# A change to a kernel

A Trainium2 kernel in raw Bass. Each change is traced through the code before it is run; then its result is given, and at the end why.

## The inputs

The reference program's inputs, by name, type and shape:

~~~text
x: float32 [6250, 256]
src: int32 [106250]
dst: int32 [106250]
edge_attr_256: float32 [106250, 256]
L0_gnn_W1: float32 [256, 256]
L0_gnn_b1: float32 [256]
L0_gnn_W2: float32 [256, 256]
L0_gnn_b2: float32 [256]
L0_mix_wq: float32 [256, 256]
L0_mix_bq: float32 [256]
L0_mix_wk: float32 [256, 256]
L0_mix_bk: float32 [256]
L0_mix_wv: float32 [256, 256]
L0_mix_bv: float32 [256]
L0_mix_wo: float32 [256, 256]
L0_mix_bo: float32 [256]
L0_ffn_Wr: float32 [256, 8]
L0_ffn_br: float32 [8]
L0_ffn_W1: float32 [8, 256, 512]
L0_ffn_b1: float32 [8, 512]
L0_ffn_W2: float32 [8, 512, 256]
L0_ffn_b2: float32 [8, 256]
L0_ffn_gamma: float32 [256]
L0_ffn_beta: float32 [256]
~~~

## The kernel

This version passes the check below. Parts that the changes do not touch are left out, as marked.

~~~python
import numpy as np
import concourse.bass as bass
from concourse import mybir
from contextlib import ExitStack
F32 = mybir.dt.float32
F32R = mybir.dt.float32r
I32 = mybir.dt.int32
U32 = mybir.dt.uint32
ALU = mybir.AluOpType
ACT = mybir.ActivationFunctionType
AX = mybir.AxisListType
N = 6250
D = 256
KC = D // 128
NE = 106250
TOK = 125
NT = N // TOK
BLK = 2 * TOK
NB = N // BLK
# ... lines 20 to 23 left out
EPS = 1e-5
SLOPE = 0.015
GRP, NG = 256, 4
SUP = GRP * NG
NSUP = -(-NE // SUP)
# ... lines 29 to 31 left out
GWIN = 32
SHIFT = 60
WIN = 160
PAD = 38
AGW = SHIFT * (NSUP - 1) + WIN
PW = SHIFT + WIN
assert NSUP % 2 == 0 and AGW >= PAD + N and N % BLK == 0
# ... lines 39 to 44 stand in the diff
    return not isinstance(b, int) or 0 <= b < n
def run_steps(eng, step, first, low, doubles, end):
    for k in range(first, low):
        step(k, k % 2)
    with eng.Fori(0, doubles) as i:
        for p in range(2):
            step(2 * i + (low + p), (low + p) % 2)
    for k in range(low + 2 * doubles, end):
        step(k, k % 2)
def three_products(pe, out, a, b, first, last):
    (ah, al), (bh, bl) = a, b
    pe.matmul(out, ah, bh, start=first, stop=False)
    pe.matmul(out, ah, bl, start=False, stop=False)
    return pe.matmul(out, al, bh, start=False, stop=last)
# ... lines 59 to 61 left out
def _build(nc, a, out, ctx):
    def sb(name, shape, dt=F32, stack=None):
        return (stack or ctx).enter_context(nc.sbuf_tensor(name, shape, dt))
    def sem(name, stack=None):
        return ctx.enter_context(nc.semaphore(name))
    ps = ctx.enter_context(nc.psum_tensor("ps", [128, 8, 512], F32))
    def bank(i, n=1):
        return ps[:, i:i + n, :].rearrange("p b n -> p (b n)")
    x = sb("x", [TOK, NT, D])
    mv = sb("mv", [TOK, NT, 2])
    rstd = sb("rstd", [TOK, NT, 1])
    half3 = sb("half3", [TOK, 1])
    nv, nh, ny, nw = (sb(n, [TOK, 2, 2, 1]) for n in ("nv", "nh", "ny", "nw"))
    ni = sb("ni", [TOK, 2, 2, 1], I32)
    mvs = sb("mvs", [TOK, 2, 2, 2])
    ident = sb("ident", [128, 128])
    ones = sb("ones", [128, 128])
    flag = sb("flag", [1, 1], I32)
    mean_t = sb("mean_t", [128, KC])
    agg_stack = ctx.enter_context(ExitStack())
    aggT = sb("aggT", [128, KC, AGW], F32, agg_stack)
    dstf = sb("dstf", [128, NSUP, 8], F32, agg_stack)
    edge_stack = ExitStack()
    ring = sb("ring", [128, 4, NG, 2 * D], F32, edge_stack)
# ... lines 86 to 90 left out
    rows = sb("rows", [128, 2, 2, D], F32, edge_stack)
    first_x = [sem(f"first_x{c}") for c in range(4)]
    x_in = [sem(f"x_in{c}") for c in range(2)]
    edges_in = [sem(f"edges_in{c}") for c in range(4)]
    edges_used = sem("edges_used")
    oh1_ready, oh2_ready = sem("oh1_ready"), sem("oh2_ready")
    rows_ps, rows_ready = sem("rows_ps"), sem("rows_ready")
    win_ps, agg_added = sem("win_ps"), sem("agg_added")
    consts = sem("consts")
    zeroed = sem("zeroed")
    EARLY = 5
    dst_in = sem("dst_in")
    dst_ready = sem("dst_ready")
# ... lines 104 to 119 left out
    def onehot1(dve, u, par):
        if due(2 * u - 2):
            dve.wait_ge(edges_used, 2 * u - 2)
        dve.tensor_tensor(
            oh1[:, par],
            rel[:, bass.ds(2 * u, 2), :].rearrange("p s c -> p (s c)").unsqueeze(2).to_broadcast([128, 16, GWIN]),
            iota[:, 0:GWIN].unsqueeze(1).to_broadcast([128, 16, GWIN]), ALU.is_equal).then_inc(oh1_ready, 1)
    def onehot2(dve, u, par):
        if due(u - 1):
            dve.wait_ge(win_ps, u - 1)
        dve.tensor_tensor(
            oh2[:, par],
            rowrel[:, bass.ds(2 * u, 2)].unsqueeze(2).to_broadcast([128, 2, WIN]),
            iota[:, 0:WIN].unsqueeze(1).to_broadcast([128, 2, WIN]), ALU.is_equal).then_inc(oh2_ready, 1)
# ... lines 134 to 145 left out
    def rows_out(act, u, par):
# ... lines 147 to 149 left out
        act.activation(rows[:, par], psR[:, :, :], ACT.Copy).then_inc(rows_ready, 1)
    def sum_windows(pe, u, par, follows):
# ... lines 152 to 156 left out
        for h in range(2):
            for f in range(KC):
                last = pe.matmul(psW[:, f, SHIFT * h:SHIFT * h + WIN], rows[:, par, h, 128 * f:128 * f + 128],
                                 oh2[:, par, h, :], start=(h == 0 and f == 0), stop=(h == 1 and f == 1),
                                 skip_group_check=True)
        last.then_inc(win_ps, 1)
    def add_window(dve, u, par):
# ... lines 164 to 166 left out
        if isinstance(u, int) and u in (0, EARLY):
            dve.wait_ge(zeroed, 1 if u == 0 else 2)
        w = aggT[:, :, bass.ds(2 * SHIFT * u, PW)]
        dve.tensor_tensor(w, w, psW[:, :, 0:PW], ALU.add).then_inc(agg_added, 1)
    root_seed, root_step = sem("root_seed"), sem("root_step")
    def root_of(par):
        return nv[:, par], nh[:, par], ni[:, par], ny[:, par], nw[:, par]
    def seed_root(dve, var, tiles_of, done):
        v, h, i, y, _ = tiles_of
        dve.tensor_scalar(v, var, EPS, None, ALU.add).then_inc(root_seed, 1)
        dve.tensor_scalar(h, var, EPS, -0.5, ALU.add, ALU.mult).then_inc(root_seed, 1)
        dve.wait_ge(root_seed, 4 * done + 1)
        dve.tensor_scalar(i, v.bitcast(I32), 1, None, ALU.logical_shift_right).then_inc(root_seed, 1)
        dve.wait_ge(root_seed, 4 * done + 3)
        dve.tensor_scalar(y.bitcast(I32), i, -1.0, MAGIC, ALU.mult, ALU.add).then_inc(root_seed, 1)
    def newton_root(pool, tiles_of, done):
        _, h, _, y, w = tiles_of
        pool.wait_ge(root_seed, 4 * done + 4)
        c = ROOT_OPS * done
        for it in range(ROOT_STEPS):
            if it:
                pool.wait_ge(root_step, c)
            pool.tensor_tensor(w, y, y, ALU.mult).then_inc(root_step, 1)
            pool.wait_ge(root_step, c + 1)
            pool.tensor_tensor(w, w, h, ALU.mult).then_inc(root_step, 1)
            pool.wait_ge(root_step, c + 2)
            pool.tensor_tensor(w, w, half3[:].unsqueeze(1).to_broadcast(w.shape), ALU.add).then_inc(root_step, 1)
            pool.wait_ge(root_step, c + 3)
            pool.tensor_tensor(y, y, w, ALU.mult).then_inc(root_step, 1)
            c = c + 4
# ... lines 197 to 216 left out
    def scratch(t, dims, shape, dt):
        flat = t[:].rearrange(dims).bitcast(dt)[:, 0:NSUP * shape]
# ... lines 219 to 230 left out
    w_in = [sem("w_in_kv"), sem("w_in_qo"), sem("b_in")]
    w_split, w_rest = sem("w_split"), sem("w_rest")
    stats, dchk = sem("stats"), sem("dchk")
    mask_ready = sem("mask_ready")
    bn1_ready, mv1_ready = sem("bn1_ready"), sem("mv1_ready")
    flag_ps, flag_set = sem("flag_ps"), sem("flag_set")
    xn_ready, xt_ps, xh_ready, xl_ready = sem("xn_ready"), sem("xt_ps"), sem("xh_ready"), sem("xl_ready")
    kv_ps, kvt_ready, ek_ready, kf_ready = (sem(n) for n in ("kv_ps", "kvt_ready", "ek_ready", "kf_ready"))
    kv_summed, kvm_f, kvm_h, kvm_l = sem("kv_summed"), sem("kvm_f"), sem("kvm_h"), sem("kvm_l")
# ... lines 240 to 244 left out
    with nc.Block() as block:
        @block.sync
        def _(sp):
            def load_x(b, par):
                if due(b - 5):
                    sp.wait_ge(bn1_ready, b - 1)
                sp.dma_start(x[:, bass.ds(2 * b, 2), :], xv[:, bass.ds(2 * b, 2), :]).then_inc(
# ... lines 252 to 268 left out
        def _(act):
# ... lines 270 to 275 left out
            act.activation(wkv[0][:], wraw[:].rearrange("p c a n -> p c (a n)"), ACT.Copy).then_inc(w_split, 1)
            def step(k, kp):
                if live(k + 1):
# ... lines 279 to 281 left out
                    act.activation(xt[0][:, 1 - kp], psT[:, :, :], ACT.Copy).then_inc(xh_ready, 1)
# ... lines 283 to 295 left out
                if isinstance(k, int) and k == 23:
                    act.wait_ge(w_in[1], 32)
                    act.activation(wq[0][:], wraw[:, :, 0, :], ACT.Copy).then_inc(w_split, 1)
                    act.activation(wo[0][:], wraw[:, :, 1, :], ACT.Copy).then_inc(w_split, 1)
# ... lines 300 to 303 left out
            act.activation(kvm[0][:], kvf, ACT.Copy).then_inc(kvm_h, 1)
        @block.gpsimd
        def _(pool):
# ... lines 307 to 321 left out
            pool.memset(aggT[:, :, 0:early], 0.0).then_inc(zeroed, 1)
# ... lines 323 to 325 left out
            def step(k, kp):
                newton_root(pool, root_of(kp), k + 4)
                if isinstance(k, int) and k == -3:
                    pool.memset(aggT[:, :, early:], 0.0).then_inc(zeroed, 1)
# ... lines 330 to 336 left out
            pool.wait_ge(kf_ready, NT)
# ... lines 338 to 342 left out
        def _(dve):
            def normalize(b, par):
                dve.wait_ge(root_step, ROOT_OPS * (b + 1))
# ... lines 346 to 353 left out
            def step(k, kp):
# ... lines 355 to 371 left out
                if live(k + 1):
                    dve.wait_ge(xh_ready, k + 2)
                    dve.tensor_tensor(xt[1][:, 1 - kp], psT[:, :, :], xt[0][:, 1 - kp].bitcast(F32),
                                      ALU.subtract).then_inc(xl_ready, 1)
# ... lines 376 to 381 left out
                if isinstance(k, int) and k == -2:
                    dve.wait_ge(w_split, 1)
                    dve.tensor_tensor(wkv[1][:], wraw[:].rearrange("p c a n -> p c (a n)"), wkv[0][:].bitcast(F32),
                                      ALU.subtract).then_inc(w_rest, 1)
                    dve.wait_ge(w_in[2], 48)
                    dve.wait_ge(consts, 5)
                if live(k - 1):
                    for t in range(2):
# ... lines 390 to 393 left out
                        dve.scalar_tensor_tensor(kf[:, 1 - kp, t, :], ek[:, t, :], 1.0, rk[:, t, :],
                                                 ALU.min, ALU.add).then_inc(kf_ready, 1)
                if live(k):
                    for t in range(2):
# ... lines 398 to 400 left out
                        dve.tensor_tensor(kvt[:, kp, t, :, 0:128], psKV[t][0:TOK, :].rearrange("p (a n) -> p a n", a=4),
                                          bkv[:], ALU.add).then_inc(kvt_ready, 1)
                if isinstance(k, int) and k == 1:
                    dve.wait_ge(flag_ps, 1)
                    dve.tensor_copy(flag[:], bank(7)[0:1, 0:1]).then_inc(flag_set, 1)
                    dve.wait_ge(dst_ready, 7)
                if isinstance(k, int) and k == 24:
                    dve.wait_ge(w_split, 3)
                    dve.tensor_tensor(wq[1][:], wraw[:, :, 0, :], wq[0][:].bitcast(F32), ALU.subtract).then_inc(w_rest, 1)
                    dve.tensor_tensor(wo[1][:], wraw[:, :, 1, :], wo[0][:].bitcast(F32), ALU.subtract).then_inc(w_rest, 1)
# ... lines 411 to 422 left out
            dve.tensor_tensor(rel[:].rearrange("p s (g j) -> p (s g) j", j=2), d4,
                              basef[:].rearrange("p s g -> p (s g)").unsqueeze(2).to_broadcast([128, NSUP * NG, 2]),
                              ALU.subtract).then_inc(dchk, 1)
            dve.tensor_tensor(rowrel[:], rowrel[:], rowoff[:], ALU.add).then_inc(dchk, 1)
# ... lines 427 to 441 left out
            dve.tensor_reduce(badsum[:], bad[:], AX.X, ALU.add).then_inc(dchk, 1)
            run_steps(dve, step, -2, 3, 9, 26)
            dve.wait_ge(kv_summed, NB)
# ... lines 445 to 452 left out
            dve.tensor_tensor(kvm[1][:], kvf, kvm[0][:].bitcast(F32), ALU.subtract).then_inc(kvm_l, 1)
        @block.tensor
        def _(pe):
            pe.wait_ge(consts, 4)
            def step(k, kp):
# ... lines 458 to 466 left out
                if isinstance(k, int) and k == 0:
                    pe.wait_ge(dchk, 9)
                    pe.matmul(bank(7)[0:1, 0:1], badsum[:], ones[:, 0:1], start=True, stop=True).then_inc(flag_ps, 1)
# ... lines 470 to 473 left out
                if live(k):
# ... lines 475 to 478 left out
                    for t in range(2):
# ... lines 480 to 483 left out
                        for c in range(KC):
                            last = three_products(pe, psKV[t][0:TOK, :],
# ... lines 486 to 490 left out
                if live(k - 1):
                    pe.wait_ge(kf_ready, 2 * k)
                    for t in range(2):
                        for c in range(KC):
                            first = isinstance(k, int) and k == 1 and t == 0 and c == 0
                            end = isinstance(k, int) and k == NB and t == 1
                            last = pe.matmul(psA[:, c, :], kf[:, 1 - kp, t, 128 * c:128 * c + 128],
                                             kvt[:, 1 - kp, t, 2 + c, :], start=first, stop=end, skip_group_check=True)
                    last.then_inc(kv_summed, 1)
            run_steps(pe, step, -4, 3, 9, 26)
    s1.close()
    s2 = ExitStack()
    eq = sb("eq", [128, KC, BLK], F32, s2)
    rq = sb("rq", [128, KC, BLK], F32, s2)
    qf = sb("qf", [128, KC, BLK], F32, s2)
    qs = [sb(f"qs{i}", [128, 2, KC, BLK], F32R, s2) for i in range(2)]
    den = sb("den", [TOK, 2, KC, 4], F32, s2)
    rden = sb("rden", [TOK, 2, KC, 4], F32, s2)
    at = sb("at", [TOK, 2, 2, D], F32, s2)
    ats = [sb(f"ats{i}", [128, 2, KC, BLK], F32R, s2) for i in range(2)]
    b_out = sb("b_out", [TOK, D], F32, s2)
    b_out2 = sb("b_out2", [TOK, D], F32, s2)
    xnb = sb("xnb", [TOK, 2, D], F32, s2)
    b2_in, b2_sum = sem("b2_in"), sem("b2_sum")
    xn2_ready, xt2_ps, xh2_ready, xl2_ready = (sem(n) for n in ("xn2_ready", "xt2_ps", "xh2_ready", "xl2_ready"))
    q_ps, eq_ready, rq_ready, q_ready, qh_ready, ql_ready = (
        sem(n) for n in ("q_ps", "eq_ready", "rq_ready", "q_ready", "qh_ready", "ql_ready"))
    att_ps, den_ready, rden_ready, at_ready, at_t, ah_ready, al_ready = (
        sem(n) for n in ("att_ps", "den_ready", "rden_ready", "at_ready", "at_t", "ah_ready", "al_ready"))
    mix_ps, xnb_ready, x_xn, x_mixed = sem("mix_ps"), sem("xnb_ready"), sem("x_xn"), sem("x_mixed")
    def halves(i):
        return bank(i)[:, 0:KC * BLK].rearrange("p (c n) -> p c n", c=KC)
    def tiles(i):
        return bank(i)[0:TOK, :].rearrange("p (t n) -> p t n", t=2)
# ... lines 525 to 527 left out
    flat = ring[:].rearrange("p s g n -> p s (g n)")
    raw3 = flat[:, 0, 0:2 * KC * D].rearrange("p (w c n) -> p w c n", w=2, c=KC)
    w1 = wq
    w2 = [t[:].rearrange("p b c n -> p (b c n)")[:, 0:KC * D].rearrange("p (c n) -> p c n", c=KC) for t in xt]
    w3_in, w3_h, w3_l = sem("w3_in"), sem("w3_h"), sem("w3_l")
    g_edges = ring[:, 1]
    g_oh = flat[:, 2, 0:8 * BLK].rearrange("p (c n) -> p c n", c=8)
    g_node = flat[:, 3, 0:BLK]
    g_in, g_ready, g_ps, g_added, g_nodes, g_zero, agg_final = (
        sem(n) for n in ("g_in", "g_ready", "g_ps", "g_added", "g_nodes", "g_zero", "agg_final"))
# ... lines 538 to 550 stand in the diff
        def _(sp):
            def step(k, kp):
                load_pair(sp, k + (2 + U0), kp)
            run_steps(sp, step, 0, 2, 9, 22)
            sp.dma_start(b1[:], a["gnn_b1"]).then_inc(b1_in, 16)
            def load(n, src):
                sp.wait_ge(g_added, n + 1)
                sp.dma_start(g_edges, src).then_inc(g_in, 16)
            general = sp.value_load(flag[0:1, 0:1], min_val=0, max_val=512)
            with sp.If(general != 0):
                with sp.Fori(0, NB) as nb:
                    with sp.Fori(0, NSUP - 1) as s:
                        load(nb * NSUP + s, e_sup[bass.ds(s, 1)].rearrange("o p g n -> (o p) g n"))
# ... lines 564 to 566 left out
        def _(act):
            act.dma_start(b_out[:], bcast(a["bo"])).then_inc(b2_in, 16)
            act.dma_start(b_out2[:], bcast(a["gnn_b2"])).then_inc(b2_in, 16)
            def step(k, kp):
                if live(k + 1):
# ... lines 572 to 574 left out
                    act.activation(xt[0][:, 1 - kp], psT, ACT.Copy).then_inc(xh2_ready, 1)
                if live(k):
# ... lines 577 to 579 left out
                    for c in range(KC):
                        act.activation(eq[:, c, :], psQ[:, c, :], ACT.Exp, bias=bq[:, c:c + 1])
                        last = act.activation(rq[:, c, :], psQ[:, c, :], ACT.Relu, bias=bq[:, c:c + 1])
                    last.then_inc(eq_ready, 1)
                if live(k - 2):
                    act.wait_ge(at_t, k - 1)
                    if due(k - 3):
                        act.wait_ge(mix_ps, k - 3)
                    act.activation(ats[0][:, kp], psO, ACT.Copy).then_inc(ah_ready, 1)
                if live(k):
                    act.wait_ge(q_ready, k + 1)
                    if due(k - 1):
                        act.wait_ge(att_ps, k - 1)
                    act.activation(qs[0][:, kp], qf[:], ACT.Copy).then_inc(qh_ready, 1)
                if live(k + 2, NPAIR - U0):
                    rows_out(act, k + (2 + U0), kp)
                if isinstance(k, int) and k == 22:
                    act.wait_ge(edges_used, 2 * NPAIR - 2)
                    act.dma_start(raw3[:, 0], a["gnn_w1t"].rearrange("(c p) n -> p c n", p=128)).then_inc(w3_in, 16)
                    act.dma_start(raw3[:, 1], a["gnn_w2t"].rearrange("(c p) n -> p c n", p=128)).then_inc(w3_in, 16)
                if isinstance(k, int) and k == 24:
                    act.wait_ge(w3_in, 32)
                    act.wait_ge(q_ps, NB)
                    act.activation(w1[0][:], raw3[:, 0], ACT.Copy).then_inc(w3_h, 1)
                    act.activation(w2[0], raw3[:, 1], ACT.Copy).then_inc(w3_h, 1)
            def step3(k, kp):
# ... lines 606 to 622 stand in the diff
                        act.wait_ge(hf_ready, k - 1)
                    for c in range(KC):
                        last = act.activation(z[kp][:, c, :], psH[kp][:, c, :], ACT.Identity, bias=b1[:, c:c + 1])
                    last.then_inc(z_ready, 1)
            run_steps(act, step, -2, 4, 7, 26)
            act.wait_ge(b1_in, 16)
            act.wait_ge(agg_final, 1)
            step3(-1, 1)
            step(26, 0)
            run_steps(act, step3, 0, 3, 10, 26)
        @block.gpsimd
        def _(pool):
            pool.wait_ge(b2_in, 32)
            pool.tensor_tensor(b_out[:], b_out[:], b_out2[:], ALU.add).then_inc(b2_sum, 1)
            pool.wait_ge(b2_sum, 1)
            def step(k, kp):
                if live(k):
# ... lines 640 to 642 left out
                    pool.tensor_tensor(xnb[:], xn[:, kp], b_out[:].unsqueeze(1).to_broadcast([TOK, 2, D]), ALU.add)\
                        .then_inc(xnb_ready, 1)
                    pool.wait_ge(xnb_ready, k + 1)
                    xb = x[:, bass.ds(2 * k, 2), :]
                    pool.tensor_tensor(xb, xb, xnb[:], ALU.add).then_inc(x_xn, 1)
                    pool.wait_ge(qh_ready, k + 1)
                    pool.tensor_tensor(qs[1][:, kp], qf[:], qs[0][:, kp].bitcast(F32), ALU.subtract)\
                        .then_inc(ql_ready, 1)
# ... lines 651 to 665 stand in the diff
                if due(b - 1):
                    dve.wait_ge(xt2_ps, b - 1)
                    dve.wait_ge(x_xn, b - 1)
                for t in range(2):
                    last = dve.tensor_scalar(xn[:, par, t, :], x[:, bass.ds(2 * b + t, 1), :].rearrange("p o d -> p (o d)"),
                                             mv[:, bass.ds(2 * b + t, 1), 0:1].rearrange("p o d -> p (o d)"),
                                             rstd[:, bass.ds(2 * b + t, 1), :].rearrange("p o d -> p (o d)"),
                                             ALU.subtract, ALU.mult)
                last.then_inc(xn2_ready, 1)
            def step(k, kp):
                if live(k + 2, NPAIR - U0):
                    onehot2(dve, k + (2 + U0), kp)
                if live(k - 2):
                    dve.wait_ge(att_ps, k - 1)
                    dve.tensor_scalar(den[:], psN[:, :, :, 128:132], 1e-6, None, ALU.add).then_inc(den_ready, 1)
# ... lines 681 to 685 left out
                    for t in range(2):
                        last = dve.tensor_tensor(
                            at[:, kp, t, :].rearrange("p (c h n) -> p c h n", c=KC, h=4),
                            psN[:, t, :, 0:128].rearrange("p c (h n) -> p c h n", h=4),
                            rden[:, t].unsqueeze(3).to_broadcast([TOK, KC, 4, HD]), ALU.mult)
# ... lines 691 to 693 left out
                if live(k + 1):
                    dve.wait_ge(xh2_ready, k + 2)
                    dve.tensor_tensor(xt[1][:, 1 - kp], psT, xt[0][:, 1 - kp].bitcast(F32),
                                      ALU.subtract).then_inc(xl2_ready, 1)
                if live(k):
# ... lines 699 to 701 left out
                    dve.scalar_tensor_tensor(qf[:], eq[:], 1.0, rq[:], ALU.min, ALU.add).then_inc(q_ready, 1)
                if live(k - 2):
                    dve.wait_ge(ah_ready, k - 1)
                    dve.tensor_tensor(ats[1][:, kp], psO, ats[0][:, kp].bitcast(F32), ALU.subtract).then_inc(al_ready, 1)
# ... lines 706 to 709 left out
                if live(k - 3):
                    dve.wait_ge(mix_ps, k - 2)
                    dve.wait_ge(x_xn, k - 2)
                    xb = x[:, bass.ds(2 * (k - 3), 2), :]
                    dve.tensor_tensor(xb, xb, psM, ALU.add).then_inc(x_mixed, 1)
                if isinstance(k, int) and k == 25:
                    for i, w in enumerate((w1, w2)):
                        dve.wait_ge(w3_h, i + 1)
                        dve.tensor_tensor(w[1][:], raw3[:, i], w[0][:].bitcast(F32), ALU.subtract).then_inc(w3_l, 1)
            def step3(k, kp):
                if live(k - 3):
                    dve.wait_ge(y_ps, k - 2)
                    if live(k - 4) and due(k - 3):
# ... lines 723 to 753 stand in the diff
                dve.tensor_tensor(g_oh, dstf[:, bass.ds(s, 1), :].rearrange("p s c -> p (s c)").unsqueeze(2).to_broadcast([128, 8, BLK]),
                                  g_node.unsqueeze(1).to_broadcast([128, 8, BLK]), ALU.is_equal).then_inc(g_ready, 1)
                dve.wait_ge(g_ps, n + 1)
                w = aggT[:, :, bass.ds(BLK * nb + PAD, BLK)]
                dve.tensor_tensor(w, w, psG, ALU.add).then_inc(g_added, 1)
                dve.wait_ge(g_added, n + 2)
            dve.wait_ge(g_zero, 1)
            dve.wait_ge(agg_added, NPAIR)
            general = dve.value_load(flag[0:1, 0:1], min_val=0, max_val=512)
            with dve.If(general != 0):
                dve.memset(aggT[:], 0.0).then_inc(g_added, 1)
                dve.wait_ge(g_added, 1)
                with dve.Fori(0, NB) as nb:
                    dve.tensor_scalar(g_node, g_node, float(BLK), None, ALU.add).then_inc(g_nodes, 1)
# ... lines 768 to 774 left out
            step3(1, 1)
            step(27, 1)
            run_steps(dve, step3, 2, 6, 9, 30)
        @block.tensor
        def _(pe):
            def step(k, kp):
# ... lines 781 to 789 left out
                if live(k):
# ... lines 791 to 794 left out
                    for o in range(KC):
                        for c in range(KC):
                            last = three_products(pe, psQ[:, o, :], [w[:, c, 128 * o:128 * o + 128] for w in wq],
# ... lines 798 to 814 left out
                if live(k - 3):
# ... lines 816 to 819 left out
                    for t in range(2):
                        for c in range(KC):
                            last = three_products(pe, psM[:, t, :], [w[:, 1 - kp, c, TOK * t:TOK * t + TOK] for w in ats],
                                                  [w[:, c, :] for w in wo], c == 0, c == KC - 1)
                    last.then_inc(mix_ps, 1)
                if live(k - 1):
                    pe.wait_ge(ql_ready, k)
                    if isinstance(k, int) and k == 1:
                        pe.wait_ge(kvm_l, 1)
                    for t in range(2):
                        for c in range(KC):
                            last = three_products(pe, psN[:, t, c, :],
                                                  [w[:, 1 - kp, c, TOK * t:TOK * t + TOK] for w in qs],
                                                  [w[:, c, :] for w in kvm], True, True)
                    last.then_inc(att_ps, 1)
            def step3(k, kp):
                if live(k):
                    pe.wait_ge(gl_ready, k + 1)
                    if due(k - 1):
                        pe.wait_ge(z_ready, k - 1)
# ... lines 840 to 846 stand in the diff
                    if due(k - 3):
# ... lines 848 to 854 stand in the diff
            def sums(n):
                pe.wait_ge(g_in, 16 * n + 16)
                pe.wait_ge(g_ready, n + 1)
                for f in range(KC):
                    for c in range(8):
                        o = (c % 2) * D + 128 * f
                        last = pe.matmul(psG[:, f, :], g_edges[:, c // 2, o:o + 128], g_oh[:, c, :],
# ... lines 862 to 864 left out
            with pe.If(general != 0):
                with pe.Fori(0, NB * NSUP) as n:
                    sums(n)
            pe.end_ifs()
            for k in range(END2, 28):
                step(k, k % 2)
                if k == 25:
                    pe.wait_ge(w3_l, 2)
                if k in (25, 26):
                    step3(k - 25, (k - 25) % 2)
            run_steps(pe, step3, 2, 5, 10, 27)
    s2.close()
# ... lines 877 to 884 stand in the diff
    raw1 = sb("raw1", [128, TOPK, KC, FF])
    raw2 = sb("raw2", [128, TOPK, FC, D])
    ws2 = sb("ws2", [128, TOPK, FC, D])
    e1 = [sb(f"e1{i}", [128, TOPK, KC, FF], F32R) for i in range(2)]
    e2 = [sb(f"e2{i}", [128, TOPK, FC, D], F32R) for i in range(2)]
    eb1 = sb("eb1", [128, TOPK, FC])
    eb2 = sb("eb2", [TOK, TOPK, D])
    b2w = sb("b2w", [TOK, D])
    gamma, beta = sb("gamma", [TOK, D]), sb("beta", [TOK, D])
    wr = sb("wr", [128, KC, EXP])
    br = sb("br", [1, EXP])
    r = sb("r", [1, 12, EXP])
    idx = sb("idx", [1, EXP], U32)
    wb = sb("wb", [128, TOPK])
    r_in, r_dve, r_act, r_ps = sem("r_in"), sem("r_dve"), sem("r_act"), sem("r_ps")
    idx_ready = sem("idx_ready")
# ... lines 901 to 908 stand in the diff
    g = sb("g", [128, 4, 2, BLK])
    gs = [sb(f"gs{i}", [128, 2, 8, BLK], F32R) for i in range(2)]
    z5 = sb("z5", [TOK, 2, 2, D])
    bn5 = sb("bn5", [TOK, 2, 6])
    zn = sb("zn", [TOK, 2, D])
    zg = sb("zg", [TOK, 2, D])
    o5 = sb("o5", [TOK, 2, 2, D])
    names = ("xn5_ready", "u5_ready", "xt5_ps", "xh5_ready", "xl5_ready", "f_ps", "g_act", "gh_done", "gl_done",
             "e_ps", "z5_ready", "bn5_ready", "mv5_ready", "zn_ready", "zg_ready", "x1b_ready", "o5_ready")
    (xn5_ready, u5_ready, xt5_ps, xh5_ready, xl5_ready, f_ps, g_act, gh_done, gl_done,
     e_ps, z5_ready, bn5_ready, mv5_ready, zn_ready, zg_ready, x1b_ready, o5_ready) = (sem(n) for n in names)
# ... lines 920 to 928 stand in the diff
    with nc.Block() as block:
        @block.sync
        def _(sp):
            sp.dma_start(wr[:], a["wr"].rearrange("(c p) n -> p c n", p=128)).then_inc(r_in, 16)
            sp.dma_start(br[:], a["br"]).then_inc(r_in, 16)
            sp.dma_start(gamma[:], bcast(a["gamma"])).then_inc(r_in, 16)
# ... lines 935 to 937 left out
            for i, e in enumerate(es):
                sp.dma_start(raw1[:, i], a["w1"].rearrange("e (c p) n -> e p c n", p=128)[bass.ds(e, 1)]
                             .rearrange("o p c n -> (o p) c n")).then_inc(e1_in[i], 16)
                sp.dma_start(eb1[:, i], a["b1"][bass.ds(e, 1)].rearrange("o p c -> (o p) c")).then_inc(e1_in[i], 16)
            for i, e in enumerate(es):
                sp.dma_start(raw2[:, i], a["w2"].rearrange("e (c p) n -> e p c n", p=128)[bass.ds(e, 1)]
                             .rearrange("o p c n -> (o p) c n")).then_inc(e2_in, 16)
                sp.dma_start(eb2[:, i], bcast(a["b2"][bass.ds(e, 1)].rearrange("o n -> (o n)"))).then_inc(eb_in, 16)
            def step(k, kp):
                sp.wait_ge(o5_ready, k + 1)
                sp.dma_start(ov[:, bass.ds(2 * k, 2), :], o5[:, kp]).then_inc(out_done[kp], 16)
            run_steps(sp, step, 0, 1, 12, 25)
            sp.wait_ge(out_done[0], 16 * 13)
# ... lines 951 to 957 stand in the diff
            act.wait_ge(r_dve, 11)
            act.activation(r[:, 4, :], r[:, 3, :], ACT.Exp, bias=r[:, 8, 3:4]).then_inc(r_act, 1)
            act.wait_ge(r_dve, 17)
            act.activation(r[:, 7, 0:TOPK], r[:, 6, 0:TOPK], ACT.Exp, bias=r[:, 8, 6:7]).then_inc(r_act, 1)
            act.activation(gelu_one[:, 0:1], half3[0:1, :], ACT.Gelu)
            def step(k, kp):
                if live(k):
                    for j in range(4):
# ... lines 966 to 976 left out
                        act.activation(gs[0][:, kp, 2 * j:2 * j + 2, :], g[:, j], ACT.Copy).then_inc(gh_done, 1)
                        if j == 2 and live(k + 1):
                            act.wait_ge(xt5_ps, k + 2)
                            act.activation(xs[0][:, 1 - kp], psT, ACT.Copy).then_inc(xh5_ready, 1)
                elif k == -1:
                    act.wait_ge(xt5_ps, 1)
                    act.activation(xs[0][:, 0], psT, ACT.Copy).then_inc(xh5_ready, 1)
            step(-1, 1)
            for i in range(TOPK):
                act.wait_ge(e1_in[i], 32)
                act.activation(e1[0][:, i], raw1[:, i], ACT.Copy).then_inc(e1_h, 1)
            step(0, 0)
            act.wait_ge(e2_w, 1)
            act.activation(e2[0][:], ws2[:], ACT.Copy).then_inc(e2_h, 1)
            run_steps(act, step, 1, 2, 11, 25)
        @block.gpsimd
        def _(pool):
            gb = gamma[:].unsqueeze(1).to_broadcast([TOK, 2, D])
            bb = beta[:].unsqueeze(1).to_broadcast([TOK, 2, D])
            b2 = b2w[:].unsqueeze(1).to_broadcast([TOK, 2, D])
            pool.wait_ge(b2_ready, 2)
            def step(k, kp):
                if live(k - 3):
# ... lines 1000 to 1002 left out
                    pool.tensor_tensor(zg[:], zn[:], gb, ALU.mult).then_inc(zg_ready, 1)
                if live(k - 2):
                    newton_root(pool, root_of(kp), ROOTS3 + k - 2)
                    xb = rows2(x, k - 2)
                    pool.tensor_tensor(xb, xb, bb, ALU.add).then_inc(x1b_ready, 1)
                if live(k):
# ... lines 1009 to 1011 left out
                    pool.tensor_tensor(u5[:, kp], xn5[:, kp], b2, ALU.add).then_inc(u5_ready, 1)
            run_steps(pool, step, 0, 5, 9, 28)
        @block.vector
        def _(dve):
            c = [0]
            def chained(ins):
# ... lines 1018 to 1031 stand in the diff
            dve.wait_ge(mean_ps, 1)
            dve.tensor_scalar(mean_t[:], psMean, 1.0 / (SAME * N), None, ALU.mult).then_inc(mean_out, 1)
            n = [0]
            def link(ins):
                n[0] += 1
                ins.then_inc(r_dve, 1)
                dve.wait_ge(r_dve, n[0])
            def softmax(src, dst, col, act_done, width):
                link(dve.tensor_reduce(r[:, 8, col + 1:col + 2], r[:, src, 0:width], AX.X, ALU.max))
                link(dve.tensor_scalar(r[:, 8, col:col + 1], r[:, 8, col + 1:col + 2], -1.0, None, ALU.mult))
                dve.wait_ge(r_act, act_done)
                link(dve.tensor_reduce(r[:, 8, col + 2:col + 3], r[:, src + 1, 0:width], AX.X, ALU.add))
                link(dve.reciprocal(r[:, 9, col:col + 1], r[:, 8, col + 2:col + 3]))
                link(dve.tensor_scalar(r[:, dst, 0:width], r[:, src + 1, 0:width], r[:, 9, col:col + 1], None, ALU.mult))
            dve.wait_ge(r_in, 64)
            dve.wait_ge(r_ps, 1)
            link(dve.tensor_tensor(r[:, 0, :], psRt[0:1, 0:EXP], br[:], ALU.add))
            softmax(0, 2, 0, 1, EXP)
            link(dve.tensor_scalar(r[:, 10, :], r[:, 2, :], float(N), None, ALU.mult))
            link(dve.reciprocal(r[:, 11, :], r[:, 10, :]))
            link(dve.tensor_scalar(r[:, 10, :], r[:, 11, :], CAP, 1.0, ALU.mult, ALU.min))
            dve.tensor_tensor(r[:, 3, :], r[:, 2, :], r[:, 10, :], ALU.mult).then_inc(r_ps, 1)
# ... lines 1054 to 1059 left out
            link(dve.tensor_copy(wb[:], psRt[:, 8:8 + TOPK]))
            def normalize(b, par):
# ... lines 1062 to 1064 left out
                for t in range(2):
                    n = 2 * b + t
                    last = dve.tensor_scalar(xn5[:, par, t, :], x[:, bass.ds(n, 1), :].rearrange("p o d -> p (o d)"),
                                             mv[:, bass.ds(n, 1), 0:1].rearrange("p o d -> p (o d)"),
                                             rstd[:, bass.ds(n, 1), :].rearrange("p o d -> p (o d)"),
                                             ALU.subtract, ALU.mult)
                last.then_inc(xn5_ready, 1)
            def lower_x(b, par):
                dve.wait_ge(xh5_ready, b + 1)
                dve.tensor_tensor(xs[1][:, par], psT, xs[0][:, par].bitcast(F32), ALU.subtract).then_inc(xl5_ready, 1)
            def step(k, kp):
                if live(k - 2):
# ... lines 1077 to 1080 left out
                    dve.tensor_tensor(z5[:, kp], psE, u5[:, kp], ALU.add).then_inc(z5_ready, 1)
# ... lines 1082 to 1084 left out
                    for t in range(2):
                        last = dve.bn_stats(bn5[:, t, :], z5[:, kp, t, :])
# ... lines 1087 to 1090 left out
                if live(k - 2):
                    if not live(k + 1):
                        dve.wait_ge(bn5_ready, k - 1)
                    for t in range(2):
                        last = dve.bn_aggr(mvs[:, kp, t, :], bn5[:, t, :])
                    last.then_inc(mv5_ready, 1)
                    dve.wait_ge(mv5_ready, k - 1)
                    seed_root(dve, mvs[:, kp, :, 1:2], root_of(kp), ROOTS3 + k - 2)
# ... lines 1099 to 1107 left out
            def lower_part(k, par, j):
                dve.wait_ge(gh_done, 4 * k + j + 1)
                dve.tensor_tensor(gs[1][:, par, 2 * j:2 * j + 2, :], g[:, j], gs[0][:, par, 2 * j:2 * j + 2, :].bitcast(F32),
                                  ALU.subtract).then_inc(gl_done, 1)
            def last_norm(b, par):
                dve.wait_ge(root_step, ROOT_OPS * (ROOTS3 + b + 1))
                if due(b):
                    dve.wait_ge(zg_ready, b)
                for t in range(2):
                    last = dve.tensor_scalar(zn[:, t, :], z5[:, par, t, :], mvs[:, par, t, 0:1], ny[:, par, t, :],
                                             ALU.subtract, ALU.mult)
                last.then_inc(zn_ready, 1)
            def last_sum(b, par):
# ... lines 1121 to 1124 left out
                dve.tensor_tensor(o5[:, par], zg[:], rows2(x, b), ALU.add).then_inc(o5_ready, 1)
            step(-1, 1)
            for i in range(TOPK):
                dve.wait_ge(e1_h, i + 1)
                dve.tensor_tensor(e1[1][:, i], raw1[:, i], e1[0][:, i].bitcast(F32), ALU.subtract).then_inc(e1_l, 1)
            dve.wait_ge(e2_in, 16 * TOPK)
            for i in range(TOPK):
                last = dve.tensor_scalar(ws2[:, i], raw2[:, i], wb[:, i:i + 1], None, ALU.mult)
            last.then_inc(e2_w, 1)
            dve.wait_ge(eb_in, 16 * TOPK)
            dve.tensor_scalar(b2w[:], eb2[:, 0], wb[0:TOK, 0:1], None, ALU.mult).then_inc(b2_ready, 1)
            dve.wait_ge(b2_ready, 1)
            dve.scalar_tensor_tensor(b2w[:], eb2[:, 1], wb[0:TOK, 1:2], b2w[:], ALU.mult, ALU.add).then_inc(b2_ready, 1)
            step(0, 0)
            dve.wait_ge(e2_h, 1)
            dve.tensor_tensor(e2[1][:], ws2[:], e2[0][:].bitcast(F32), ALU.subtract).then_inc(e2_l, 1)
# ... lines 1141 to 1152 stand in the diff
                pe.matmul(psMean[:, c:c + 1], xr[:, 128 * c:128 * c + 128], ones[:, 0:1], start=(c == 0), stop=False,
                          skip_group_check=True)
                last = pe.matmul(psMean[:, c:c + 1], ones[0:TOK, :], rm_sum[:, 1:2], start=False, stop=(c == KC - 1),
                                 skip_group_check=True)
            last.then_inc(mean_ps, 1)
            pe.wait_ge(r_in, 64)
            pe.wait_ge(mean_out, 1)
            for c in range(KC):
                last = pe.matmul(psRt[0:1, 0:EXP], mean_t[:, c:c + 1], wr[:, c, :], start=(c == 0), stop=(c == KC - 1))
            last.then_inc(r_ps, 1)
            pe.wait_ge(r_dve, 20)
            pe.matmul(psRt[:, 8:8 + TOPK], ones[0:1, :], r[0:1, 1, 0:TOPK], start=True, stop=True).then_inc(r_ps, 1)
# ... lines 1165 to 1173 left out
            def step(k, kp):
                if live(k):
                    pe.wait_ge(xl5_ready, k + 1)
                    for j in range(4):
                        if isinstance(k, int) and k == 0 and j % 2 == 0:
# ... lines 1179 to 1181 left out
                        for i in range(2):
                            c = 2 * j + i
                            e, f = c // FC, c % FC
                            for kc in range(KC):
                                last = three_products(pe, psF[j][:, i, :], [w[:, e, kc, 128 * f:128 * f + 128] for w in e1],
# ... lines 1187 to 1192 left out
                if isinstance(k, int) and k == 1:
                    pe.wait_ge(e2_l, 1)
                if live(k - 1):
# ... lines 1196 to 1198 left out
                    for t in range(2):
                        for c in range(8):
                            last = three_products(pe, psE[:, t, :],
# ... lines 1202 to 1204 left out
            run_steps(pe, step, -1, 2, 11, 26)
# ... lines 1206 to 1232 left out
~~~

## The check

Each version is built for the chip and then run in the instruction-level simulator with its race detector on. The run must end, and the outputs must be finite and agree with the reference within bounds. A version can fail by a data race, a semaphore race, a deadlock, NaN or inf, wrong values, a read of memory that it has not written, or a refusal by the build. The simulator fills memory that was never written with NaN and refuses most reads of bytes that still belong to an earlier tile.

## Change 1, to the kernel above

~~~diff
--- before.py
+++ after.py
@@ -39,6 +39,7 @@
 MAGIC = 1597463007.0
 ROOT_STEPS = 3
 ROOT_OPS = 4 * ROOT_STEPS
+SOON = 40
 def due(n):
     return not isinstance(n, int) or n > 0
 def live(b, n=NB):
@@ -538,13 +539,25 @@
     psG = halves(0)
     b1 = sb("b1", [128, KC], F32, s2)
     bn3 = sb("bn3", [TOK, 2, 6], F32, s2)
-    ag, z, hf, hs = qs, [eq, rq], qf, ats
+    ag, z, hf, hs = qs, [eq, rq], [qf[:], flat[:, 2, 0:KC * BLK].rearrange("p (c n) -> p c n", c=KC)], ats
     b1_in = sem("b1_in")
     gh_ready, gl_ready, h_ps, z_ready, hf_ready, hh_ready, hl_ready, y_ps = (
         sem(n) for n in ("gh_ready", "gl_ready", "h_ps", "z_ready", "hf_ready", "hh_ready", "hl_ready", "y_ps"))
     x1_ready, bn3_ready, mv3_ready, kept3 = (sem(n) for n in ("x1_ready", "bn3_ready", "mv3_ready", "kept3"))
     psH, psY = [halves(0), halves(1)], [tiles(2), tiles(3)]
+    sv, sh, sw = (sb(n, [TOK, SOON, 1], F32, s2) for n in ("sv", "sh", "sw"))
+    si = sb("si", [TOK, SOON, 1], I32, s2)
+    soon = (sv[:], sh[:], si[:], rstd[:, 0:SOON, :], sw[:])
     gdone = sb("gdone", [1, 1], F32, s2)
+    psX = bank(6)[:, 0:D]
+    SAME = 32
+    def sum_tokens(pe, first, end):
+        for t in range(first, end):
+            q = t % 4
+            last = pe.matmul(psX[SAME * q:SAME * q + SAME, :], rstd[:, t, :].to_broadcast([TOK, SAME]), x[:, t, :],
+                             start=(t < 4), stop=(t >= NT - 4), skip_group_check=True)
+        last.then_inc(xr_ps, 1)
+    xr_ps = sem("xr_ps")
     END2 = 23
     with nc.Block() as block:
         @block.sync
@@ -606,17 +619,17 @@
                 if live(k + 1):
                     if due(k):
                         act.wait_ge(h_ps, k)
-                    else:
-                        act.wait_ge(att_ps, NB)
-                    act.activation(ag[0][:, 1 - kp], aggT[:, :, bass.ds(BLK * (k + 1) + PAD, BLK)], ACT.Copy)\
+                    if isinstance(k, int) and k < 1:
+                        act.wait_ge(att_ps, NB + k)
+                    act.activation(ag[0][:, kp], aggT[:, :, bass.ds(BLK * (k + 1) + PAD, BLK)], ACT.Copy)\
                        .then_inc(gh_ready, 1)
                 if live(k - 1):
                     act.wait_ge(hf_ready, k)
                     if due(k - 2):
                         act.wait_ge(y_ps, k - 2)
-                    else:
-                        act.wait_ge(mix_ps, NB)
-                    act.activation(hs[0][:, 1 - kp], hf[:], ACT.Copy).then_inc(hh_ready, 1)
+                    if isinstance(k, int) and k < 3:
+                        act.wait_ge(mix_ps, NB + k - 2)
+                    act.activation(hs[0][:, kp], hf[1 - kp], ACT.Copy).then_inc(hh_ready, 1)
                 if live(k):
                     act.wait_ge(h_ps, k + 1)
                     if due(k - 1):
@@ -651,15 +664,20 @@
             def step3(k, kp):
                 if live(k + 1):
                     pool.wait_ge(gh_ready, k + 2)
-                    pool.tensor_tensor(ag[1][:, 1 - kp], aggT[:, :, bass.ds(BLK * (k + 1) + PAD, BLK)],
-                                       ag[0][:, 1 - kp].bitcast(F32), ALU.subtract).then_inc(gl_ready, 1)
+                    pool.tensor_tensor(ag[1][:, kp], aggT[:, :, bass.ds(BLK * (k + 1) + PAD, BLK)],
+                                       ag[0][:, kp].bitcast(F32), ALU.subtract).then_inc(gl_ready, 1)
+                if live(k - 1):
+                    pool.wait_ge(hh_ready, k)
+                    pool.tensor_tensor(hs[1][:, kp], hf[1 - kp], hs[0][:, kp].bitcast(F32),
+                                       ALU.subtract).then_inc(hl_ready, 1)
             run_steps(pool, step, -2, 4, 7, 22)
             pool.wait_ge(edges_used, 2 * NPAIR)
             pool.iota(g_node, pattern=[[1, BLK]], base=-BLK, channel_multiplier=0,
                       allow_small_or_imprecise_dtypes=True).then_inc(g_zero, 1)
             for k in range(22, NB):
                 step(k, k % 2)
-            run_steps(pool, step3, -1, 0, 12, 24)
+            run_steps(pool, step3, -1, 1, 11, 26)
+            newton_root(pool, soon, NB)
         @block.vector
         def _(dve):
             def normalize(b, par):
@@ -723,31 +741,37 @@
                         dve.wait_ge(x1_ready, k - 3)
                     xb = x[:, bass.ds(2 * (k - 3), 2), :]
                     dve.tensor_tensor(xb, xb, psY[1 - kp], ALU.add).then_inc(x1_ready, 1)
+                if live(k - 1):
+                    dve.wait_ge(z_ready, k)
+                    if due(k - 2):
+                        dve.wait_ge(hl_ready, k - 2)
+                    zb = z[1 - kp][:]
+                    dve.scalar_tensor_tensor(hf[1 - kp], zb, SLOPE, zb, ALU.mult, ALU.max).then_inc(hf_ready, 1)
+                if live(k - 4):
+                    if not live(k - 3):
+                        dve.wait_ge(x1_ready, k - 3)
+                    for t in range(2):
+                        last = dve.bn_stats(bn3[:, t, :], x[:, bass.ds(2 * (k - 4) + t, 1), :].rearrange("p o d -> p (o d)"))
+                    last.then_inc(bn3_ready, 1)
+                    dve.wait_ge(bn3_ready, k - 3)
                 if live(k - 5):
                     dve.wait_ge(mv3_ready, k - 4)
                     dve.tensor_scalar(mv[:, bass.ds(2 * (k - 5), 2), :], mvs[:, 1 - kp], 1.0, None, ALU.mult)\
                        .then_inc(kept3, 1)
-                if live(k - 1):
-                    dve.wait_ge(z_ready, k)
-                    if due(k - 1):
-                        dve.wait_ge(hl_ready, k - 1)
-                    zb = z[1 - kp][:]
-                    dve.scalar_tensor_tensor(hf[:], zb, SLOPE, zb, ALU.mult, ALU.max).then_inc(hf_ready, 1)
-                if live(k - 4):
-                    if not live(k - 3):
-                        dve.wait_ge(x1_ready, k - 3)
-                    for t in range(2):
-                        last = dve.bn_stats(bn3[:, t, :], x[:, bass.ds(2 * (k - 4) + t, 1), :].rearrange("p o d -> p (o d)"))
-                    last.then_inc(bn3_ready, 1)
-                    dve.wait_ge(bn3_ready, k - 3)
-                if live(k - 1):
-                    dve.wait_ge(hh_ready, k)
-                    dve.tensor_tensor(hs[1][:, 1 - kp], hf[:], hs[0][:, 1 - kp].bitcast(F32),
-                                      ALU.subtract).then_inc(hl_ready, 1)
                 if live(k - 4):
                     for t in range(2):
                         last = dve.bn_aggr(mvs[:, kp, t, :], bn3[:, t, :])
                     last.then_inc(mv3_ready, 1)
+                if isinstance(k, int) and k == SOON // 2 + 4:
+                    dve.wait_ge(kept3, SOON // 2)
+                    dve.tensor_scalar(sv[:], mv[:, 0:SOON, 1:2], EPS, None, ALU.add).then_inc(root_seed, 1)
+                    dve.tensor_scalar(sh[:], mv[:, 0:SOON, 1:2], EPS, -0.5, ALU.add, ALU.mult).then_inc(root_seed, 1)
+                if isinstance(k, int) and k == SOON // 2 + 5:
+                    dve.wait_ge(root_seed, 4 * NB + 1)
+                    dve.tensor_scalar(si[:], sv[:].bitcast(I32), 1, None, ALU.logical_shift_right).then_inc(root_seed, 1)
+                    dve.wait_ge(root_seed, 4 * NB + 3)
+                    dve.tensor_scalar(rstd[:, 0:SOON, :].bitcast(I32), si[:], -1.0, MAGIC, ALU.mult, ALU.add)\
+                       .then_inc(root_seed, 1)
             run_steps(dve, step, -2, 4, 7, END2)
             def take(n, s, nb):
                 dve.wait_ge(g_nodes, nb + 1)
@@ -840,7 +864,7 @@
                     for o in range(KC):
                         for c in range(KC):
                             last = three_products(pe, psH[kp][:, o, :], [w[:, c, 128 * o:128 * o + 128] for w in w1],
-                                                  [w[:, kp, c, :] for w in ag], c == 0, c == KC - 1)
+                                                  [w[:, 1 - kp, c, :] for w in ag], c == 0, c == KC - 1)
                     last.then_inc(h_ps, 1)
                 if live(k - 2):
                     pe.wait_ge(hl_ready, k - 1)
@@ -848,7 +872,7 @@
                         pe.wait_ge(x1_ready, k - 3)
                     for t in range(2):
                         for c in range(KC):
-                            last = three_products(pe, psY[kp][:, t, :], [w[:, kp, c, TOK * t:TOK * t + TOK] for w in hs],
+                            last = three_products(pe, psY[kp][:, t, :], [w[:, 1 - kp, c, TOK * t:TOK * t + TOK] for w in hs],
                                                   [w[:, c, :] for w in w2], c == 0, c == KC - 1)
                     last.then_inc(y_ps, 1)
             run_steps(pe, step, -2, 4, 7, END2)
@@ -877,8 +901,9 @@
     attn_stack.close()
     edge_stack.close()
     agg_stack.close()
-    vroot, hroot, wroot, rm = (sb(n, [TOK, NT, 1]) for n in ("vroot", "hroot", "wroot", "rm"))
-    iroot = sb("iroot", [TOK, NT, 1], I32)
+    vroot, hroot, wroot = (sb(n, [TOK, NT - SOON, 1]) for n in ("vroot", "hroot", "wroot"))
+    iroot = sb("iroot", [TOK, NT - SOON, 1], I32)
+    rm = sb("rm", [TOK, NT, 1])
     rm_sum = sb("rm_sum", [TOK, 2])
     xr = sb("xr", [128, D])
     gelu_one = sb("gelu_one", [1, 2])
@@ -901,8 +926,8 @@
     e1_in = [sem(f"e1_in{i}") for i in range(TOPK)]
     e2_in, eb_in = sem("e2_in"), sem("eb_in")
     e1_h, e1_l, e2_w, e2_h, e2_l, b2_ready = (sem(n) for n in ("e1_h", "e1_l", "e2_w", "e2_h", "e2_l", "b2_ready"))
-    chain, xr_ps, xr_ready, rm_ready, mean_ps, mean_out = (
-        sem(n) for n in ("chain", "xr_ps", "xr_ready", "rm_ready", "mean_ps", "mean_out"))
+    chain, xr_ready, rm_ready, mean_ps, mean_out = (
+        sem(n) for n in ("chain", "xr_ready", "rm_ready", "mean_ps", "mean_out"))
     xn5 = sb("xn5", [TOK, 2, 2, D])
     u5 = sb("u5", [TOK, 2, 2, D])
     xs = [sb(f"xs{i}", [128, 2, KC, BLK], F32R) for i in range(2)]
@@ -920,9 +945,8 @@
     out_done = [sem(f"out_done{i}") for i in range(2)]
     psF = [halves(j) for j in range(4)]
     psT, psE = halves(4), tiles(5)
-    psX, psMean, psRt = bank(6)[:, 0:D], bank(7)[:, 0:KC], bank(7)[:, KC:KC + 16]
-    SAME = 32
-    ROOTS3 = NB
+    psMean, psRt = bank(7)[:, 0:KC], bank(7)[:, KC:KC + 16]
+    ROOTS3 = NB + 1
     ov = out.rearrange("(t p) d -> p t d", p=TOK)
     def rows2(t, b, n=2):
         return t[:, bass.ds(2 * b, n), :]
@@ -951,7 +975,7 @@
             sp.wait_ge(out_done[1], 16 * 12)
         @block.scalar
         def _(act):
-            act.wait_ge(xr_ps, 1)
+            act.wait_ge(xr_ps, 2)
             act.activation(xr[:], psX, ACT.Copy).then_inc(xr_ready, 1)
             act.wait_ge(r_dve, 3)
             act.activation(r[:, 1, :], r[:, 0, :], ACT.Exp, bias=r[:, 8, 0:1]).then_inc(r_act, 1)
@@ -1018,14 +1042,15 @@
                 c[0] += 1
                 ins.then_inc(chain, 1)
                 dve.wait_ge(chain, c[0])
-            chained(dve.tensor_scalar(vroot[:], mv[:, :, 1:2], EPS, None, ALU.add))
+            late = rstd[:, SOON:NT, :]
+            chained(dve.tensor_scalar(vroot[:], mv[:, SOON:NT, 1:2], EPS, None, ALU.add))
             chained(dve.tensor_scalar(iroot[:], vroot[:].bitcast(I32), 1, None, ALU.logical_shift_right))
-            chained(dve.tensor_scalar(rstd[:].bitcast(I32), iroot[:], -1.0, MAGIC, ALU.mult, ALU.add))
+            chained(dve.tensor_scalar(late.bitcast(I32), iroot[:], -1.0, MAGIC, ALU.mult, ALU.add))
             chained(dve.tensor_scalar(hroot[:], vroot[:], -0.5, None, ALU.mult))
             for _ in range(ROOT_STEPS):
-                chained(dve.tensor_tensor(wroot[:], rstd[:], rstd[:], ALU.mult))
+                chained(dve.tensor_tensor(wroot[:], late, late, ALU.mult))
                 chained(dve.tensor_tensor(wroot[:], wroot[:], hroot[:], ALU.mult))
-                chained(dve.scalar_tensor_tensor(rstd[:], wroot[:], 1.5, rstd[:], ALU.add, ALU.mult))
+                chained(dve.scalar_tensor_tensor(late, wroot[:], 1.5, late, ALU.add, ALU.mult))
             chained(dve.tensor_tensor(rm[:], rstd[:], mv[:, :, 0:1], ALU.mult))
             chained(dve.tensor_reduce(rm_sum[:, 0:1], rm[:].rearrange("p t o -> p (t o)"), AX.X, ALU.add))
             dve.tensor_scalar(rm_sum[:, 1:2], rm_sum[:, 0:1], -float(SAME), None, ALU.mult).then_inc(rm_ready, 1)
@@ -1141,12 +1166,10 @@
             run_steps(dve, step, 1, 5, 9, 28)
         @block.tensor
         def _(pe):
+            pe.wait_ge(root_step, ROOT_OPS * (NB + 1))
+            sum_tokens(pe, 0, SOON)
             pe.wait_ge(chain, 4 + 3 * ROOT_STEPS)
-            for t in range(NT):
-                q = t % 4
-                last = pe.matmul(psX[32 * q:32 * q + 32, :], rstd[:, t, :].to_broadcast([TOK, 32]), x[:, t, :],
-                                 start=(t < 4), stop=(t >= NT - 4), skip_group_check=True)
-            last.then_inc(xr_ps, 1)
+            sum_tokens(pe, SOON, NT)
             pe.wait_ge(xr_ready, 1)
             pe.wait_ge(rm_ready, 1)
             for c in range(KC):
~~~

### Trace

1. The hunks, in order.
 - `SOON = 40`, a new constant.
 - `hf` becomes two buffers: `qf[:]`, and 500 words of ring slot 2. New `sv, sh, sw, si` of [125,40,1] go in `s2`, with a tuple `soon` over `rstd[:, 0:40]`. `psX` (bank 6), `SAME`, `xr_ps` and `sum_tokens` move up.
 - Scalar `step3`: slots of `ag[0]`, `hs[0]` flip to `kp`; waits `att_ps` NB+k for k<1 and `mix_ps` NB+k-2 for k<3.
 - Pool `step3`: `ag[1]` slot flips, it takes over `hs[1]`/`hl_ready`, loop bounds become -1,1,11,26, then `newton_root(pool, soon, NB)`.
 - Vector `step3`: reordered, `hs[1]` removed, two seeding pieces at k=24 and k=25.
 - Tensor `step3`: reads `ag`, `hs` at `1 - kp`.
 - Last block: roots for 10 tiles only, `ROOTS3 = NB + 1`, `xr_ps` awaited at 2, token sum in two parts.

2. Slots of `ag`. Block b=k+1 is written at slot kp=(b+1)%2, and Tensor reads block k at `1 - kp`=(k+1)%2. These agree. `ag` is `qs`, in which block 23 holds slot 1 and block 24 slot 0. At k=-1 slot 1 is written after `att_ps` 24, so blocks 0..23 are finished. At k=0 slot 0 is written after 25. At k=1, `due(1)` gives `h_ps` 1 and frees slot 1 from block 0. At k=10, block 11 takes slot 0 after `h_ps` 10, whose last count is block 9 in slot 0. Pool writes `ag[1]` only after `gh_ready` k+2, behind those same waits.

3. Slots of `hs`. Block k-1 goes to slot kp and Tensor reads block k-2 at (k-1)%2, the same slot. At k=1 slot 1 waits for `mix_ps` 24 (block 23); at k=2 slot 0 waits for 25; at k=3 `y_ps` 1 frees block 0's slot 1. The scalar loop has 0, 1, 2 as Python ints, so both special waits are emitted. Pool writes `hs[1]` after `hh_ready` k, which follows them.

4. Pool loop. Static -1 and 0, dynamic 1..22, static 23, 24, 25. For dynamic k, k+1 ≤ 23 and k-1 ≥ 0, so `live` returning True is right. `gl_ready` gets blocks 0..24 and `hl_ready` gets 25 increments (k=1..25). Tensor's final `hl_ready` 25 is met. Pool's operands are all SBUF, which is required since the Trainium skill's PSUM page bars this engine from PSUM.

5. Does ring slot 2 still belong to someone when `hf[1]` is first written (Vector k=2)? Vector earlier runs `dve.wait_ge(g_zero, 1)`, raised by Pool after `edges_used` 2*NPAIR. In the general branch `g_oh` lies there, and each `take` waits `g_ps` n+1 and then its own addition. `raw3` is slot 0. The bytes are free.

6. Reuse of `hf`. Vector at k writes slot (k-1)%2 after `hl_ready` k-2, meaning Pool finished block k-3, the previous tenant; Pool's op itself waited on Scalar's copy by `hh_ready`. k=2 needs no wait because slot 1 is new. k=1 overwrites `qf`: `z_ready` 1 needs `h_ps` 1, `gl_ready` 1, and that Pool op follows Pool's read of block 24's `qf`; Scalar's own `z` also follows its `qf` copy. Ordered.

7. Is there a cycle? Vector k waits for `y_ps` k-2 (Tensor k-1), `z_ready` k (Scalar k-1) and `hl_ready` k-2 (Pool k-2). Tensor k waits for `gl_ready` k+1 (Pool k-1) and `hl_ready` k-1 (Pool k-1). Scalar k waits for `hf_ready` k (Vector k) and `h_ps` k+1 (Tensor k). Pool k waits for Scalar k. Nothing points forward. At the seam, Scalar `step3(-1, 1)` before `step(26, 0)` needs `att_ps` 24, from Tensor step 24. Scalar k=1 needs `mix_ps` 24 from Tensor step 26, which needs block 23's `al_ready` from Vector step 25. Scalar k=2 needs 25 from Tensor step 27, which needs block 24's split from Scalar `step(26)` and Vector `step(26)`; Vector `step3(1, 1)` and `step(27, 1)` are not ahead of it. No cycle shows.

8. Reordered Vector body. `bn_stats` at k now precedes the wait `mv3_ready` k-4, so does it overwrite `bn3` while `bn_aggr` of k-1 reads? Both are Vector instructions, an earlier read against a later write, with the x addition and the `hf` op between them. The skill's PSUM page gives strict FIFO and its Vector page a pipeline flush before the next op; the warning about the flush concerns a read after a write. This is the weakest ordering here, but the read comes first. The read after write on `bn3` still has `bn3_ready` k-3, and `mvs` to `mv` has `mv3_ready` k-4. `mvs` slots: kept reads `1 - kp`, filled at k-1; correct.

9. Seeding. Vector runs 2..5 static, 6..23 dynamic, 24..29 static, so both int tests fire. By k=24, `kept3` has counted k=5..24, that is 20, blocks 0..19, tiles 0..39: the wait 20 is exact. `root_seed` stands at 4*25=100; `sv`, `sh` bring 102, then the wait 101 precedes `si`, 103 precedes the magic step, and 104 results. Vector's FIFO makes 101 mean `sv`. Pool waits 4*25+4=104 and counts `root_step` from 300 to 312. Shapes: `half3` [125,1] broadcasts to [125,40,1]; h is -0.5(var+eps), as in `seed_root`. Old readers of `rstd` in `normalize` are earlier Vector instructions.

10. Last block. Tensor waits 12*26=312, then sums tiles 0..39 while Vector writes `rstd[:, 40:50]`, disjoint bytes. x of tiles 0..39 was finished by step 22, before the seed that leads to 312. Starts at t<4 clear only their own 32-partition quadrant of bank 6, and the group continues in the second call. `xr_ps` reaches 1, then 2; Scalar waits 2. `chain` still reaches 4+9=13 before the second part. `ROOTS3`=26 gives seed base 104 and step base 312, matching.

11. Vector's `rm` reads all of `rstd`, including Pool's 40 tiles, with no `root_step` wait. Is anything ordering it? Pool's writes are in the preceding block. The kernel relies on the block boundary: in the last block `sp.dma_start(wr[:]...)` runs first into re-allocated space, and `vroot` reads `mv` right after the final `kept3` write without a wait. That printed dependence requires completion at the boundary, so Pool's writes are covered, as is the reuse of `sv`, `sh`, `sw`.

12. `s2` grows by 4*40*4=640 bytes; the total cannot be formed because allocations are left out. `late.bitcast(I32)` is a view of 4-byte data. `xr_ps` is defined before any call of `sum_tokens`.

13. Weighing: slot flips, counts and the two root stages all agree. The riskiest new access is the `rm` read of Pool's `rstd` part, closed by the boundary on which `vroot` already depends; next is `bn3`, closed by Vector's in-order reads. Unprinted space is a small remainder. The forecast is that the version passes.

Verdict before the run: it passes the check (chance of passing: 82 in 100).

### Result

The version failed with a data race.

~~~text
RaceCondition: Single-core race (core 0)
WRITE(bn3) without proper synchronization with prior op READ(bn3) which is DVE instruction #866, but this WRITE is only synchronized with DVE instructions through #865.
Prior Instruction I-3120 : DVE BNStatsAggregate wait:S[bn3_ready]>=1 out=[dt.float32@mvs_set:[[8, 125], [1, 2]]] in=[dt.float32@bn3_set:[[12, 125], [1, 6]]] 
Current Instruction I-3128 : DVE BNStats out=[dt.float32@bn3_set:[[12, 125], [1, 6]]] in=[dt.float32@x_set+512:[[12800, 125], [1, 256]]] 
~~~

## Trying a fix

Step 8 named this access as the weakest and cleared it by queue order. At Vector k=5, `bn_stats` of block 1 (`x_set+512`) rewrites `bn3`. The `bn_aggr` #866 of k=4 still reads it, and no wait goes past #865. A `mv3_ready` wait must precede `bn_stats`, and only the later copy to `mv` has one.

~~~diff
--- before.py
+++ after.py
@@ -749,4 +749,6 @@
                     dve.scalar_tensor_tensor(hf[1 - kp], zb, SLOPE, zb, ALU.mult, ALU.max).then_inc(hf_ready, 1)
                 if live(k - 4):
+                    if due(k - 4):
+                        dve.wait_ge(mv3_ready, k - 4)
                     if not live(k - 3):
                         dve.wait_ge(x1_ready, k - 3)
~~~

Before `bn_stats` at k, `bn_aggr` has run for k=4 to k-1, so `mv3_ready` can reach k-4 exactly, and the wait covers both reads of `bn3`. At k=4 `due(0)` emits nothing; dynamic k starts at 6. The new wait is on earlier Vector work only, so it adds no cycle. The later `mv3_ready` wait stays for k=29. `mvs` reuse remains behind the `bn3_ready` wait. A hidden fault in the ring reuse or the early roots is the remaining risk. Chance of passing: 86 in 100.

The patched version passed the check.

The run confirms that waiting for `mv3_ready` k-4 before `bn_stats` removes the race; the patched version was not run on a chip. It cures the fault, since both aggregates finish before `bn3` is rewritten. The `x` addition and the `hf` operation still run ahead of the wait; `bn_stats` and what follows it are held behind the aggregates. The later `mv3_ready` wait is redundant for k=5 to 28 and needed at k=29.

## Why change 1 failed

The deciding rule comes from the message: for the race detector, program order on this engine does not order a write after a read; a completion wait or an explicit drain must. Before the change the `kept3` piece, with its wait, stood ahead of `bn_stats`. The Trainium skill's VectorE page has a pipeline flush after each op (one not held may start earlier) and measured failures for reads after writes, removed by one intervening op; here at least one stands between each read and its overwrite, and more at k=5, so likely only the checker objects. Harm on a chip: not run.

The trace in hindsight. Step 8 found the exact pair and dismissed it: "This is the weakest ordering here, but the read comes first." It let the chip's queue order and flush answer a question about the race detector. The two waits that it then cites serve reads after writes; it names none for the overwrite. Its "with the x addition and the `hf` op between them" also fails at the end of the loop: the `hf` op is absent from k=26, and at k=28 the x addition is absent too. Listing what the `mv3_ready` wait guarded besides `mvs` before it was moved would have shown `bn3`.

Step 13 repeated the false closure as "closed by Vector's in-order reads". Step 9 used the same ground for the old `rstd` readers in `normalize`; a sound one is the wait `dve.wait_ge(kept3, SOON // 2)`, which follows completed later Vector work. Its "Vector's FIFO makes 101 mean `sv`" restates what `seed_root` does and is not what failed.

To carry over. When Vector instructions are moved across a wait on Vector's own semaphore, list every buffer that wait guarded, including overwrites of buffers read earlier, and require a completion wait, on the reader or on later work of that engine, directly or through another engine, or an explicit drain, even where the queue is in order.
